# A change to a kernel

A Trainium2 kernel in raw Bass. Each change is traced through the code before it is run; then its result is given, and at the end why.

## The inputs

From the reference program:

~~~python
kernel_name = 'mk_macaron_d1_jaxref_r8_6294f9'
~~~

The reference program's inputs, by name, type and shape:

~~~text
L0_attn_u: float32 [2, 1024, 512]
L0_attn_Lambda_ri: float32 [64, 2]
L0_attn_p_ri: float32 [64, 2]
L0_attn_q_ri: float32 [64, 2]
L0_attn_Vc_ri: float32 [64, 64, 2]
L0_attn_Ct_ri: float32 [1, 64, 2]
L0_attn_Bp: float32 [64, 1]
L0_attn_D: float32 [1]
L0_attn_log_step: float32 [1]
L0_ffn_gate_q: int32 [1376, 512]
L0_ffn_gate_scale: float32 [1376]
L0_ffn_gate_A: float32 [512, 32]
L0_ffn_gate_B: float32 [32, 1376]
L0_ffn_up_q: int32 [1376, 512]
L0_ffn_up_scale: float32 [1376]
L0_ffn_up_A: float32 [512, 32]
L0_ffn_up_B: float32 [32, 1376]
L0_ffn_down_q: int32 [512, 1376]
L0_ffn_down_scale: float32 [512]
L0_ffn_down_A: float32 [1376, 32]
L0_ffn_down_B: float32 [32, 512]
~~~

## The kernel

This version passes the check below. Parts that the changes do not touch are left out, as marked.

~~~python
from contextlib import ExitStack
import concourse.bass as bass
from concourse import mybir
ALU = mybir.AluOpType
ACT = mybir.ActivationFunctionType
F32, F16, I32 = mybir.dt.float32, mybir.dt.float16, mybir.dt.int32
P = 128
Q_ZERO, Q_STEP, LR_SCALE, EPS = 7.5, 0.005, 0.02, 1e-5
Z_SCALE = 2.0 ** 9
A_SCALE = B_SCALE = 2.0 ** 8
P_SCALE = 2.0 ** 4
H_SCALE = 2.0 ** 2
# ... lines 13 to 15 left out
def s4_macaron(nc, x_d, state_d, step_d, gq_d, uq_d, dq_d, scales_d, ds_d, a_d, b_d, da_d, db_d,
               omega_d, opk_d, tab_d, out_d):
    T, H = x_d.shape
    I = gq_d.shape[1]
    R = b_d.shape[0] // 4
    NS = state_d.shape[0]
    KH = H // P
    M = -(-I // P)
    LAST = I - (M - 1) * P
    SUBS = T // P
    TILES = T // 512
    N2 = 2 * TILES
    TS = 4
    L = H
    HH = H // 2
    HALF = HH + 2 * R
    rows = [P] * (M - 1) + [LAST]
# ... lines 33 to 39 stand in the diff
    def uses(n, m):
        return n * (EVEN if m % 2 == 0 else ODD) + m // 2
    def block(n, m):
# ... lines 43 to 45 left out
    with ExitStack() as ctx:
        def sb(name, shape, dt=F32):
            return ctx.enter_context(nc.sbuf_tensor(name, shape, dt))
        def sem(name):
            return ctx.enter_context(nc.semaphore(name))
        pair = [ctx.enter_context(nc.psum_tensor(f"banks{2 * i}_{2 * i + 1}", [P, 2, 512], F32)) for i in range(4)]
        bank = [pair[i // 2][:, i % 2, :] for i in range(8)]
        gate_bank, up_bank = (bank[0], bank[2]), (bank[1], bank[3])
# ... lines 54 to 61 left out
        gw, uw = w[:, GATE1:GATE1 + KH, :], w[:, UP1:UP1 + KH, :]
        dw = sb("dw", [P, M, H + 2 * R], F16)
        a_w = sb("a_w", [P, KH, 4 * R], F16)
# ... lines 65 to 69 left out
        xT_all = sb("xT", [P, 14 * HH])
        zs_all = sb("zs", [P, 7 * HH])
        z16_all = sb("z16", [P, 14 * HH])
# ... lines 73 to 75 left out
        PT = sb("PT", [P, 2, 512], F16)
# ... lines 77 to 105 left out
        cs = sb("cs", [P, KH, 8])
# ... lines 107 to 109 left out
        fold = sb("fold", [P, 6, 2])
# ... lines 111 to 127 left out
        xT = view(xT_all, 0, P, 2, 14, HH, dt=F16)
        zs = view(zs_all, 0, P, 7, HH)
        z16 = view(z16_all, 0, P, 2, 2, 7, HH, dt=F16)
        xT_plain = view(xT_all, 0, P, 2, KH, 512, dt=F16)
        zs_plain = view(zs_all, 0, P, 2, H)
        z16_plain = view(z16_all, 0, P, TS, 2, H, dt=F16)
# ... lines 134 to 146 left out
        DQ = 7
# ... lines 148 to 153 left out
        tab = view(ring, 0, P, 2, 2, L)
        k_row, k_pad = view(ring, 4352, 1, L), view(ring, 5120, 1, 2, P + L, dt=F16)
# ... lines 156 to 160 left out
        toep16, dsum = view(ring, 5760, P, 2, L, dt=F16), view(ring, 6656, P, H)
        s_x = [sem(f"x_sub{j}_loaded") for j in range(TS)]
        s_xrest = [sem(f"x_rest_part{c}_loaded") for c in range(2)]
# ... lines 164 to 173 left out
        s_released = sem("transpose_released")
# ... lines 175 to 179 left out
        s_dcast = sem("down_cast")
# ... lines 181 to 187 left out
        s_dw = sem("low_rank_down_ready")
# ... lines 189 to 194 left out
        s_exp = sem("s4_step_exp")
        s_res = sem("s4_resolvents_ready")
        s_vzero = sem("s4_vectors_cleared")
# ... lines 198 to 203 stand in the diff
        s_pad = sem("s4_kernel_row_split")
        s_kscale = sem("s4_kernel_scale_everywhere")
        s_toep = sem("s4_toeplitz_ready")
        class Ffn:
            def __init__(self):
# ... lines 209 to 212 left out
                self.agg, self.var, self.rstd = s("ln_aggregated"), s("ln_var"), s("ln_rstd")
                self.zs, self.zhi, self.z16 = s("zs"), s("z_hi"), s("z16")
                self.z_d, self.z_t = s("z_differences"), s("z_sums")
                self.zq_hi, self.zq_lo = s("z_quarters_hi"), s("z_quarters_lo")
                self.tp0, self.xT0 = s("first_x_transposed"), [s(f"first_xT{j}_ready") for j in range(4)]
                self.xT = [s(f"xT_sub{j}_ready") for j in range(4)]
# ... lines 219 to 225 left out
                self.g_mm, self.gl_mm, self.u_mm, self.ul_mm = s("g_mm"), s("gl_mm"), s("u_mm"), s("ul_mm")
# ... lines 227 to 233 left out
                self.dl_mm, self.dsum, self.x_out = s("dl_mm"), s("dsum"), s("x_updated")
# ... lines 235 to 243 left out
        def conv_group(n):
            return n - CONV_IN if 0 <= n - CONV_IN < TILES else None
# ... lines 246 to 254 left out
        def _(sp):
# ... lines 256 to 266 left out
            sp.dma_start(X[:, TS:2 * TS, :], x_v[:, TS:2 * TS, :]).then_inc(s_xrest[0], 16)
# ... lines 268 to 270 left out
            for part, (m0, m1) in zip(dq_early, ((0, 4), (4, DQ))):
# ... lines 272 to 282 left out
            sp.dma_start(X[:, 2 * TS:SUBS, :], x_v[:, 2 * TS:SUBS, :]).then_inc(s_xrest[1], 16)
            sp.wait_ge(s_gcast, len(CHUNKS))
            sp.dma_start(dq_late[:, 0:M - 1 - DQ, :],
                         dq_d[DQ * P:(M - 1) * P, :].rearrange("(m p) h -> p m h", p=P)).then_inc(s_dq[1], 16)
            sp.dma_start(dq_late[0:LAST, M - 1 - DQ, :], dq_d[(M - 1) * P:I, :]).then_inc(s_dq[1], 16)
# ... lines 288 to 292 left out
            def p_transpose(n, i):
# ... lines 294 to 297 left out
                else:
                    sp.wait_ge(f.lr_up, block(n, 0))
# ... lines 300 to 312 stand in the diff
                sp.sem_inc(s_released, 1)
                sp.dma_start(xT[:, a, :, j * P:(j + 1) * P],
                             z16[:, j, a, :, :].rearrange("p s h -> p (s h)"), transpose=True)\
# ... lines 316 to 333 left out
            for n in range(N2):
                c = conv_group(n)
# ... lines 336 to 347 stand in the diff
                    quarter_transpose(n + 1, 0, 1)
                    if c is not None:
# ... lines 350 to 354 left out
                if n + 1 < N2:
                    for i in range(TS):
                        p_transpose(n + 1, i)
                if n == 0:
                    sp.wait_ge(s_dcast, M)
                    for k in range(2):
                        for c in range(2):
# ... lines 362 to 368 stand in the diff
            stores(N2 - 1)
            sp.wait_ge(s_out, 16 * SUBS)
        @block_.gpsimd
        def _(pool):
# ... lines 373 to 379 left out
            def ln_rstd(n, *order):
                for i in order:
                    k = n * TS + i
                    after(pool, f.zs, k - TS + 1)
                    pool.wait_ge(f.var, k + 1)
                    pool.tensor_tensor(rstd[:, i, :], veps[:, i, :], minus_half[:, 0:1], ALU.pow)\
                        .then_inc(f.rstd, 1)
# ... lines 387 to 392 left out
            def link(ins):
                steps[0] += 1
                ins.then_inc(s_kp, 1)
                pool.wait_ge(s_kp, steps[0])
# ... lines 397 to 442 left out
            def z_low(n, j, half):
                q, ops = 2 * (n - FAST) + j, (slice(0, 4), slice(4, 7))[half]
                pool.wait_ge(f.zq_hi, 4 * q + 3 + half)
                pool.tensor_tensor(z16[:, j, 1, ops, :], zs[:, ops, :], z16[:, j, 0, ops, :], ALU.subtract)\
                    .then_inc(f.zq_lo, 1)
            ln_rstd(0, 0, 1, 2)
            pool.wait_ge(s_ahi, 2)
            pool.tensor_tensor(a_w[:, :, 2 * R:4 * R], a_raw, a_w[:, :, 0:2 * R], ALU.subtract).then_inc(s_aw, 1)
            ln_rstd(0, 3)
            cast_gate(0)
            cast_gate(1)
            for g, wb in enumerate((gb_w, ub_w)):
                pool.wait_ge(s_lrb[1][g], 16)
                pool.tensor_scalar(wb[:, b_parts[1]], b_raw[:, g, b_parts[1]], B_SCALE, 0.0, ALU.mult, ALU.add)\
# ... lines 457 to 482 stand in the diff
                    conv_rstds(c)
                if more:
                    ln_rstd(n + 1, 0, 1)
                for m in range(M - 1):
                    h_split(n, m)
                    if more and m == 4:
                        z_low(n + 1, 0, 0)
                        ln_rstd(n + 1, 2)
                    if more and m == 5:
                        z_low(n + 1, 0, 1)
                        ln_rstd(n + 1, 3)
# ... lines 494 to 497 left out
                if more:
                    z_low(n + 1, 1, 0)
                    z_low(n + 1, 1, 1)
# ... lines 501 to 503 left out
        def _(act):
# ... lines 505 to 510 left out
            def p_high(n, i):
# ... lines 512 to 520 left out
                for slot, part in ((0, 0), (3, 0), (2, 1)):
                    last = nc.scalar.activation(
# ... lines 523 to 525 left out
                last.then_inc(f.p_hi, 1)
            def p_out(j):
                act.wait_ge(f.p_t0, j + 1)
                nc.scalar.activation(PT[:, :, j * P:(j + 1) * P],
                                     bank[7][:, 0:P].bitcast(F16).rearrange("p (a t) -> p a t", a=2),
                                     ACT.Copy).then_inc(f.PT0, 1)
            def pd_high(n, j):
# ... lines 533 to 535 left out
                for slot, col in ((0, 0), (3, 0), (2, R)):
                    last = nc.scalar.activation(pd_stack[:, j % 2, slot, :], acc(j)[:, 1, HH + col:HH + col + R],
                                                ACT.Copy, scale=1.0 / (H_SCALE * A_SCALE))
                last.then_inc(f.pd_hi, 1)
            def pd_copy(n, j):
                act.wait_ge(f.pd_t, n * TS + j + 1)
                after(act, f.dl_mm, n * TS + j)
                nc.scalar.activation(PdT[:, j * P:(j + 1) * P], aux_banks(n)[0][:, 0:P // 2].bitcast(F16), ACT.Copy)\
                    .then_inc(f.pd_out, 1)
            def x_out(j, k, bank_t):
                act.wait_ge(f.tp0, k + 1)
                nc.scalar.activation(xT_plain[:, :, :, j * P:(j + 1) * P],
                                     bank[bank_t][:, :].bitcast(F16).rearrange("p (a k t) -> p a k t", a=2, k=KH),
                                     ACT.Copy).then_inc(f.xT0[j], 1)
            def scaled(accum, g, m):
                return nc.scalar.activation(accum, accum, ACT.Copy, scale=scales[0:rows[m], g, m:m + 1])
            def h_high(n, m):
                b, r = m % 2, rows[m]
                act.wait_ge(f.h[b], uses(n, m) + 1)
                nc.scalar.activation(hT[0:r, m, 0, :], h32[0:r, b, :], ACT.Copy).then_inc(f.hhi[b], 1)
# ... lines 556 to 567 left out
            def z_high(n, j, i):
                q, k = 2 * (n - FAST) + j, n * TS + 2 * j + 2
                ops = (slice(1, 3), slice(3, 5), slice(0, 1), slice(5, 7))[i]
# ... lines 571 to 578 stand in the diff
                    act.wait_ge(f.z_d, q + 1)
                else:
                    act.wait_ge(f.z_t, 2 * q + 2)
                nc.scalar.activation(z16[:, j, 0, ops, :], zs[:, ops, :], ACT.Copy).then_inc(f.zq_hi, 1)
# ... lines 583 to 587 left out
            def conv_high(i):
# ... lines 589 to 591 left out
                nc.scalar.activation(cz16[:, q, 0, :], czs[:, i % 2, :], ACT.Copy).then_inc(c_zhi, 1)
            def plain_blocks(n):
                for m in range(M):
# ... lines 595 to 599 left out
                    act.wait_ge(f.u_mm, n * M + m + 1)
                    scaled(up_bank[b][0:r, :], 1, m).then_inc(f.tu[b], 1)
                    if m:
                        h_high(n, m - 1)
                    if n == 0 and m == 0:
                        p_out(2)
# ... lines 606 to 613 stand in the diff
                    sums = bank[4 * s + 3][0:r, 0:HH]
                    act.wait_ge(f.p1, k + 1)
                    after(act, f.up_s, k - 1)
                    if m == 1:
                        act.wait_ge(f.x_out, n * TS)
                    nc.scalar.activation(t_up[s][0:r, 0, :], sums, ACT.Copy, scale=scales[0:r, 1, m:m + 1])\
# ... lines 620 to 622 left out
                    nc.scalar.activation(t_gate[s][0:r, 1, :], bank[4 * s + 1][0:r, 0:HH], ACT.Copy,
                                         scale=scales[0:r, 0, m:m + 1]).then_inc(f.t5, 1)
                    act.wait_ge(f.p6, k + 1)
                    nc.scalar.activation(t_up[s][0:r, 1, :], sums, ACT.Copy, scale=scales[0:r, 1, m:m + 1])\
# ... lines 627 to 629 left out
                    if n + 1 < N2 and 3 <= m <= 6:
                        z_high(n + 1, 0, m - 3)
                    if c is not None and m in (1, 7, 9):
                        conv_norm(c * TS + m // 3 - (m == 7) * 1 - (m == 9) * 1)
                    if c is not None and m in (6, 8, 10):
                        conv_high(c * TS + (m - 6) // 2)
                    act.wait_ge(f.p7, k + 1)
# ... lines 637 to 643 stand in the diff
                    fast_blocks(n, c)
                if more and n >= FAST:
                    for i in range(4):
                        z_high(n + 1, 1, i)
# ... lines 648 to 653 stand in the diff
                    conv_norm(c * TS + 3)
                    conv_high(c * TS + 3)
                pd_high(n, 0)
                pd_high(n, 1)
                pd_copy(n, 0)
                if more:
# ... lines 660 to 666 stand in the diff
                pd_high(n, 2)
                pd_copy(n, 2)
                if more:
# ... lines 670 to 672 left out
                if more:
                    p_high(n + 1, 3)
            def z_first_high(j):
                act.wait_ge(f.zs, j + 1)
                nc.scalar.activation(z16_plain[:, j, 0, :], zs_plain[:, j % 2, :], ACT.Copy).then_inc(f.zhi, 1)
            def low_rank_a_high():
                act.wait_ge(s_lr, 16)
                nc.scalar.activation(a_w[:, :, 0:2 * R], a_raw, ACT.Copy, scale=A_SCALE).then_inc(s_ahi, 1)
                nc.scalar.activation(a_raw, a_raw, ACT.Copy, scale=A_SCALE).then_inc(s_ahi, 1)
            def cast_up(c):
                act.wait_ge(s_q[c], 32)
                cols = slice(CHUNKS[c][0] * P, min(CHUNKS[c][1] * P, I))
                nc.scalar.activation(uw[:, :, cols], up_raw[c], ACT.Copy, bias=-Q_ZERO)\
                    .then_inc(s_ucast, 1)
            def low_rank_b_high(g):
                wb, cols = (gb_w, ub_w)[g], b_parts[0]
                act.wait_ge(s_lrb[0][g], 16)
                nc.scalar.activation(wb[:, cols], b_raw[:, g, cols], ACT.Copy, scale=B_SCALE).then_inc(s_bhi[g], 1)
# ... lines 691 to 708 left out
            for n in range(N2):
                tile(n)
        @block_.vector
        def _(dve):
            V = nc.vector
            def ln_stats(n, *order):
                for i in order:
                    k, s = n * TS + i, (n * TS + sub(n, i)) % SUBS
                    if n >= TILES:
                        dve.wait_ge(c_out, s + 1)
                    V.bn_stats(stats[:, :], X[:, s, :])
                    dve.drain()
                    V.bn_aggr(meanvar[:, i, :], stats[:, :]).then_inc(f.agg, 1)
                    dve.wait_ge(f.agg, k + 1)
                    V.tensor_scalar(veps[:, i, :], meanvar[:, i, 1:2], EPS, 1.0 / Z_SCALE ** 2,
                                    ALU.add, ALU.mult).then_inc(f.var, 1)
            def ln_scale(n, j):
                b, k = j % 2, n * TS + j
                after(dve, f.z16, k - 1)
# ... lines 728 to 746 stand in the diff
                              bank[bank_t][:, :].bitcast(F16).rearrange("p (a k t) -> p a k t", a=2, k=KH))\
                    .then_inc(f.xT0[j], 1)
            def z_apply(n, j):
                q = 2 * (n - FAST) + j
                after(dve, f.zq_lo, 2 * q)
                for i, ops in ((2 * j, slice(B11, B21 + 1)), (2 * j + 1, slice(0, 2))):
                    k, s = n * TS + i, (n * TS + sub(n, i)) % SUBS
                    dve.wait_ge(f.rstd, k + 1)
                    V.tensor_scalar(zs[:, ops, :], X[:, s, :].rearrange("p (c h) -> p c h", c=2),
                                    meanvar[:, i, 0:1], rstd[:, i, :], ALU.subtract, ALU.mult).then_inc(f.zs, 1)
            def z_differences(n, j):
                q = 2 * (n - FAST) + j
                dve.wait_ge(f.zs, n * TS + 2 * j + 2)
                V.tensor_tensor(zs[:, T1:T1 + 2, :], zs[:, 0:2, :], zs[:, B11:B21 + 1, :], ALU.subtract)\
                    .then_inc(f.z_d, 1)
                dve.wait_ge(f.z_d, q + 1)
                V.tensor_tensor(zs[:, T4, :], zs[:, T1, :], zs[:, T4, :], ALU.subtract).then_inc(f.z_t, 1)
            def z_sums(n, j):
                q = 2 * (n - FAST) + j
                dve.wait_ge(f.z_t, 2 * q + 1)
                V.tensor_tensor(zs[:, T2, :], zs[:, B22, :], zs[:, T1, :], ALU.subtract)
                V.tensor_tensor(zs[:, T3, :], zs[:, B22, :], zs[:, T3, :], ALU.subtract).then_inc(f.z_t, 1)
            def z_step(n, m):
                if m in (0, 1):
                    ln_stats(n, m)
                elif m in (5, 6):
                    ln_stats(n, m - 3)
                elif m in (2, 8):
                    z_apply(n, m // 8)
                elif m in (3, 9):
                    z_differences(n, m // 9)
                elif m in (4, 10):
                    z_sums(n, m // 10)
# ... lines 780 to 822 left out
            def down_read(n, j):
                b, k = j % 2, n * TS + j
                dve.wait_ge(f.d_mm[b], n * 2 + j // 2 + 1)
                after(dve, f.dsum, k - 1)
# ... lines 827 to 829 left out
            def down_add(n, j):
# ... lines 831 to 835 left out
                V.scalar_tensor_tensor(dsum[:, :], aux_banks(n)[1][:, :], 0.5 * LR_SCALE / B_SCALE,
                                       dtmp[:, b, :], ALU.mult, ALU.add).then_inc(f.dsum, 1)
                dve.wait_ge(f.dsum, k + 1)
                V.tensor_tensor(X[:, s, :], X[:, s, :], dsum[:, :], ALU.add).then_inc(f.x_out, 1)
                if n < TILES and j < 3:
                    conv_stats(n, j)
            def conv_stats(n, j):
                s = n * TS + j
                dve.wait_ge(f.x_out, s + 1)
                V.bn_stats(c_stats[:, :], X[:, s, :])
                dve.drain()
                V.bn_aggr(c_meanvar[:, :], c_stats[:, :]).then_inc(c_agg, 1)
                dve.wait_ge(c_agg, s + 1)
                V.tensor_scalar(c_nmean[:, s:s + 1], c_meanvar[:, 0:1], -1.0, None, ALU.mult)
                V.tensor_scalar(c_veps[:, s:s + 1], c_meanvar[:, 1:2], EPS, 1.0 / Z_SCALE ** 2,
                                ALU.add, ALU.mult).then_inc(c_var, 1)
            def plain_blocks(n):
# ... lines 853 to 890 stand in the diff
                    if n + 1 < N2:
                        z_step(n + 1, m)
                    if m == 7 and n - 1 < TILES:
                        conv_stats(n - 1, 3)
                    if m:
# ... lines 896 to 921 stand in the diff
                if n == 0:
                    weight_sum(2, 0, 1)
                if s4:
                    s4_row_scale()
                if c is not None:
                    conv_add(c * TS)
# ... lines 928 to 950 stand in the diff
                V.scalar_tensor_tensor(wb[last, cols], b_raw[last, g, cols], B_SCALE, wb[last, cols],
                                       ALU.mult, ALU.subtract).then_inc(s_bw, 1)
            def down_b():
                dve.wait_ge(s_lrd, 48)
                last = slice(3 * R, 4 * R)
                V.tensor_scalar(d_scale[:, :], d_scale[:, :], 0.5 * Q_STEP / H_SCALE, None, ALU.mult)
                V.tensor_scalar(db_w[:, :], db_raw, B_SCALE, None, ALU.mult).then_inc(s_dhi, 1)
                dve.wait_ge(s_dhi, 1)
                V.scalar_tensor_tensor(db_w[last, :], db_raw[last, :], B_SCALE, db_w[last, :],
                                       ALU.mult, ALU.subtract)
            def down_a():
                V.tensor_scalar(dw[:, :, H:H + R], da_raw, A_SCALE, None, ALU.mult).then_inc(s_dhi, 1)
                dve.wait_ge(s_dhi, 2)
                V.scalar_tensor_tensor(dw[:, :, H + R:H + 2 * R], da_raw, A_SCALE, dw[:, :, H:H + R],
                                       ALU.mult, ALU.subtract).then_inc(s_dw, 1)
            steps = [0]
            def link(ins):
                steps[0] += 1
                ins.then_inc(s_k, 1)
                dve.wait_ge(s_k, steps[0])
            def s4_b_copy():
                dve.wait_ge(s_bmm, 1)
                V.tensor_copy(rr[:, :, 0], bank[4][:, 0:2]).then_inc(s_bread, 1)
            def s4_vectors():
# ... lines 975 to 977 left out
                link(V.tensor_copy(rr[:, :, 1], pv))
                for i in range(2):
                    lr, li = lv[:, i, 0:1], lv[:, i, 1:2]
                    V.tensor_scalar(vt[:, 0, :], rr[:, 1, :], li, None, ALU.mult)
                    link(V.tensor_scalar(vt[:, 1, :], rr[:, 0, :], li, None, ALU.mult))
                    V.scalar_tensor_tensor(wv[:, 2 * i:2 * i + 2], rr[:, 0, :], lr, vt[:, 0, :],
                                           ALU.mult, ALU.add)
                    link(V.scalar_tensor_tensor(wv[:, 4 + 2 * i:6 + 2 * i], rr[:, 1, :], lr, vt[:, 1, :],
# ... lines 986 to 994 left out
            def weight_sum(i, *halves):
                out, a, b, op = ((S1, GATE1, GATE2, ALU.add), (S3, UP1, GATE1, ALU.subtract),
                                 (S2, S1, UP1, ALU.subtract), (S4, UP2, S2, ALU.subtract))[i]
                for k in halves:
                    if i == 0 and k == 0:
                        dve.wait_ge(s_gcast, len(CHUNKS))
                        dve.wait_ge(s_ucast, len(CHUNKS))
                    after(dve, s_wsum, (0, 0, 2, 6)[i])
                    V.tensor_tensor(w[:, out + k, :], w[:, a + k, :], w[:, b + k, :], op).then_inc(s_wsum, 1)
            def product(o, ar, ai, br, bi):
# ... lines 1005 to 1007 left out
                link(V.tensor_tensor(cw[:, 15, :], ai, br, ALU.mult))
                V.tensor_tensor(cw[:, o, :], cw[:, 12, :], cw[:, 13, :], ALU.subtract)
                link(V.tensor_tensor(cw[:, o + 1, :], cw[:, 14, :], cw[:, 15, :], ALU.add))
            def s4_sums(part):
                if part == 0:
# ... lines 1013 to 1020 stand in the diff
                else:
                    product(4, opk[:, 0, :], opk[:, 1, :], cs[:, :, 3], cs[:, :, 7])
                    link(V.tensor_scalar(cw[:, 4, :], cw[:, 4, :], 1.0, None, ALU.add))
            def s4_roots(part):
                if part == 0:
                    V.tensor_tensor(cw[:, 6, :], cw[:, 4, :], cw[:, 4, :], ALU.mult)
                    link(V.tensor_tensor(cw[:, 7, :], cw[:, 5, :], cw[:, 5, :], ALU.mult))
                    link(V.tensor_tensor(cw[:, 6, :], cw[:, 6, :], cw[:, 7, :], ALU.add))
                    link(V.reciprocal(cw[:, 7, :], cw[:, 6, :]))
                    V.tensor_tensor(cw[:, 8, :], cw[:, 4, :], cw[:, 7, :], ALU.mult)
                    link(V.scalar_tensor_tensor(cw[:, 9, :], cw[:, 5, :], -1.0, cw[:, 7, :],
                                                ALU.mult, ALU.mult))
                else:
                    product(10, cw[:, 2, :], cw[:, 3, :], cw[:, 8, :], cw[:, 9, :])
                    V.tensor_tensor(cw[:, 0, :], cs[:, :, 0], cw[:, 10, :], ALU.subtract)
                    link(V.tensor_tensor(cw[:, 1, :], cs[:, :, 4], cw[:, 11, :], ALU.subtract))
                    link(V.tensor_scalar(cw[:, 2:4, :], cw[:, 0:2, :], 2.0 / (L * Z_SCALE), None, ALU.mult))
            def s4_fold():
                lo, hi, one = slice(0, 2), slice(2, 4), paired[:, :]
                V.tensor_tensor(fold[:, 0, :], cw[:, 2, hi], one, ALU.mult)
                link(V.tensor_tensor(fold[:, 1, :], cw[:, 3, hi], cw[:, 3, lo], ALU.subtract))
                V.tensor_tensor(fold[:, 2, :], cw[:, 2, hi], fold[:, 0, :], ALU.subtract)
                link(V.tensor_tensor(fold[:, 3, :], fold[:, 1, :], one, ALU.mult))
                V.tensor_tensor(fold[:, 4, :], cw[:, 2, lo], fold[:, 0, :], ALU.add)
                V.tensor_tensor(fold[:, 5, :], fold[:, 3, :], fold[:, 2, :], ALU.add).then_inc(s_fold, 1)
                link(V.tensor_scalar(d_first[:, :], step_in[0:1, 1:2], 1.0 / Z_SCALE, None, ALU.mult))
            def s4_row_scale():
                dve.wait_ge(s_rcopy, 1)
                link(V.tensor_tensor(k_row[:, 0:1], k_row[:, 0:1], d_first[:, :], ALU.add))
                link(V.tensor_reduce(k_row_scale[:, 0:1], k_row, mybir.AxisListType.X, ALU.max,
                                     apply_absolute_value=True))
                link(V.tensor_scalar(k_row_scale[:, 1:2], k_row_scale[:, 0:1], 1e-30, 2.0 ** -13, ALU.max, ALU.mult))
                link(V.reciprocal(k_row_scale[:, 2:3], k_row_scale[:, 1:2]))
            def s4_row_split():
                link(V.tensor_scalar(k_row, k_row, k_row_scale[:, 2:3], None, ALU.mult))
                V.tensor_copy(k_pad[:, 0, P:P + L], k_row).then_inc(s_pad, 1)
                dve.wait_ge(s_pad, 2)
                V.tensor_tensor(k_pad[:, 1, P:P + L], k_row, k_pad[:, 0, P:P + L], ALU.subtract).then_inc(s_pad, 1)
# ... lines 1059 to 1082 left out
            ln_scale(0, 3)
            ln_low(0, 2)
            ln_low(0, 3)
# ... lines 1086 to 1097 left out
            for n in range(N2):
                tile(n)
        @block_.tensor
        def _(pe):
            mm = nc.tensor.matmul
            def x_transpose(j, k, bank_t):
                pe.wait_ge(f.z16, k + 1)
                if k >= 2:
                    pe.wait_ge(f.xT0[k - 2], 1)
                dst = bank[bank_t][:, :].bitcast(F16).rearrange("p (a k t) -> p a k t", a=2, k=KH)
                for a in range(2):
                    for c in range(KH):
                        last = nc.tensor.transpose(dst[:, a, c, :], z16_plain[:, j, a, c * P:(c + 1) * P],
                                                   ident16[:, :])
                last.then_inc(f.tp0, 1)
            def p_product(n, i):
# ... lines 1114 to 1121 stand in the diff
                    pe.wait_ge(f.p_stack, i - 2 if n == 0 else n * TS + i)
                def sums(out, terms):
                    for t, (x, c) in enumerate(terms):
                        last = mm(p_bank(n, i)[:, out * 4 * R:(out + 1) * 4 * R], x, a_w[:, c, :], start=(t == 0),
                                  stop=(t == len(terms) - 1))
                    return last
                def half(op, c):
                    return [(xT[:, a, 2 * op + k, s % 2 * P:(s % 2 + 1) * P], c + k) for k in range(2) for a in range(2)]
                if n < FAST:
                    last = sums(0, [(xT_plain[:, a, c, s * P:(s + 1) * P], c) for c in range(KH) for a in range(2)])
                elif i % 2 == 0:
                    sums(0, half(B11, 0))
                    last = sums(1, half(B21, 2))
                else:
                    last = sums(2, half(T1, 0) + half(B22, 2))
                last.then_inc(f.p_mm, 1)
            def p_transpose(j):
                pe.wait_ge(f.p_stack, j + 1)
                after(pe, f.PT0, j)
                for g in range(2):
                    last = nc.tensor.transpose(bank[7][:, g * P // 2:(g + 1) * P // 2].bitcast(F16),
                                               p_stack[:, j % 2, g, :, :].rearrange("p a r -> p (a r)"), ident16[:, :])
                last.then_inc(f.p_t0, 1)
            def h_ready(n, m):
                if m == 0:
                    for last in (M - 4, M - 5):
                        pe.wait_ge(f.hlo[last % 2], uses(n, last) + 1)
                if m >= M - 3:
                    pe.wait_ge(f.hlo[m % 2], uses(n, m) + 1)
            def down_pass(n, j, c, blocks):
# ... lines 1152 to 1158 left out
                for m in blocks:
                    if j == 0 and c == 0:
                        h_ready(n, m)
                        if n == 0:
                            pe.wait_ge(s_dcast, m + 1)
                    for a in range(2):
                        last = mm(acc(j)[:, 1 - c, 0:width], hT[0:rows[m], m, a, j * P:(j + 1) * P],
                                  dw[0:rows[m], m, src], start=(m == 0 and a == 0),
                                  stop=(m == M - 1 and a == 1))
                if blocks[-1] == M - 1:
                    last.then_inc((f.pd_mm, f.d_mm[j % 2])[c], 1)
# ... lines 1170 to 1182 left out
            def low_rank(n, g, m):
# ... lines 1184 to 1198 left out
                else:
                    sums, ready, done = ((gate_sums(m), f.gate_s, f.lr_gate), (up_sums(m), f.up_s, f.lr_up))[g]
                    pe.wait_ge(ready, block(n, m) + 1)
                    for c in range(2):
                        last = mm(sums[:, c, :], wb[:, cols], PT[:, g, c * HH:(c + 1) * HH], start=False, stop=True,
                                  skip_group_check=True)
                    last.then_inc(done, 1)
            def product(n, g, m):
# ... lines 1207 to 1215 left out
                for c in range(KH):
                    for a in range(2):
                        last = mm(dst[0:r, :], wg[:, c, cols], xT_plain[:, a, c, :],
                                  start=(c == 0 and a == 0), stop=(c == KH - 1 and a == 1))
                last.then_inc(done, 1)
# ... lines 1221 to 1234 left out
            def part(m, dst, blocks, op, first, ks=(0, 1)):
                r, cols = rows[m], slice(m * P, m * P + rows[m])
                for k in ks:
                    for a in range(2):
                        last = mm(dst[0:r, 0:HH], w[:, blocks + k, cols], xT[:, a, 2 * op + k, :],
                                  start=(first and k == 0 and a == 0), stop=(k == 1 and a == 1),
                                  skip_group_check=True)
                return last
            def fast_blocks(n):
                c = conv_group(n - 1)
                for m in range(M):
                    s, k = m % 2, block(n, m)
                    up_1, up_2, gate_1, gate_2 = bank[4 * s:4 * s + 4]
                    if m == 0:
                        for j in range(2):
                            pe.wait_ge(f.xTq[j], 32 * (n - FAST + 1))
# ... lines 1251 to 1263 stand in the diff
                    pe.wait_ge(f.h[s], uses(n, m))
                    part(m, up_2, S1, T1, True).then_inc(f.p5, 1)
                    pe.wait_ge(f.t11, k + 1)
                    part(m, gate_2, S2, T2, False).then_inc(f.p6, 1)
                    if m == 0:
                        pe.wait_ge(f.dsum, n * TS)
# ... lines 1270 to 1275 left out
                    pe.wait_ge(f.t5, k + 1)
                    part(m, up_2, S4, B22, False).then_inc(f.p3, 1)
# ... lines 1278 to 1284 stand in the diff
                EARLY, LATE, ALL = range(0, M - 2), range(M - 2, M), range(M)
                down_pass(n, 0, 0, EARLY)
# ... lines 1287 to 1296 left out
                if more:
# ... lines 1298 to 1301 left out
                if s4:
# ... lines 1303 to 1306 left out
                if more:
# ... lines 1308 to 1320 left out
                if more:
# ... lines 1322 to 1325 left out
                if more:
# ... lines 1327 to 1332 left out
            def state_b():
                pe.wait_ge(s_kin, 128)
                for v in range(2):
                    last = mm(bank[4][:, v:v + 1], vct[:, v, :], bp, start=True, stop=True)
                last.then_inc(s_bmm, 1)
            def cauchy():
# ... lines 1339 to 1341 left out
                for k in range(2):
                    cols, at = slice(16 * k, 16 * k + 16), slice(k * P, (k + 1) * P)
                    mm(bank[7][:, cols], res[:, 0, at], w1[:, :], start=True, stop=False)
                    last = mm(bank[7][:, cols], res[:, 1, at], w2[:, :], start=False, stop=True)
                last.then_inc(s_cauchy, 1)
            def kernel_row():
                pe.wait_ge(s_fold, 1)
# ... lines 1349 to 1355 stand in the diff
                q, c = i % TS, i // TS
                pe.wait_ge(c_zT[q], 16 * (c + 1))
                pe.wait_ge(s_toep, 32)
                after(pe, c_out, i - 1)
                for k in range(KH):
                    for a, t in (0, 0), (1, 0), (0, 1):
                        last = mm(c_bank[q][:, k * P:L], czT[:, q, a, k, :], toep16[:, t, 0:L - k * P],
                                  start=(k == 0 and a == 0 and t == 0), stop=(k == KH - 1 and t == 1))
                last.then_inc(c_mm, 1)
            pe.wait_ge(s_ident, 2)
            def warm(count):
                for _ in range(count):
                    mm(bank[7][:, P:2 * P], ident16[:, :], ident16[:, :], start=True, stop=True)
            def first_products(j):
                pe.wait_ge(f.xT0[j], 1)
                cols = slice(j * P, (j + 1) * P)
                for g, wg in enumerate((gw, uw)):
                    pe.wait_ge((s_gcast, s_ucast)[g], 1)
                    for c in range(KH):
                        for a in range(2):
                            last = mm(bank[g][:, cols], wg[:, c, 0:P], xT_plain[:, a, c, cols],
                                      start=(j == 0 and c == 0 and a == 0), stop=(c == KH - 1 and a == 1),
                                      skip_group_check=True)
                    if j == TS - 1:
                        last.then_inc((f.g_mm, f.u_mm)[g], 1)
# ... lines 1381 to 1401 left out
def kernel(**inputs):
# ... lines 1403 to 1407 left out
    H = a["L0_attn_u"].shape[-1]
    I = a["L0_ffn_gate_q"].shape[0]
    M = -(-I // P)
# ... lines 1411 to 1414 left out
    down_a = _np.zeros((M * P, a["L0_ffn_down_A"].shape[1]), a["L0_ffn_down_A"].dtype)
    down_a[:I] = a["L0_ffn_down_A"]
    down_a = down_a.reshape(M, P, -1).transpose(1, 0, 2)
# ... lines 1418 to 1425 left out
    tab = _np.stack([_np.cos(angle), _np.sin(angle)]).astype(_np.float32)
# ... lines 1427 to 1435 left out
        ("down_a", down_a), ("down_b", _np.tile(a["L0_ffn_down_B"], (4, 1))),
# ... lines 1437 to 1450 left out
~~~

## The check

Each version is built for the chip and then run in the instruction-level simulator with its race detector on. The run must end, and the outputs must be finite and agree with the reference within bounds. A version can fail by a data race, a semaphore race, a deadlock, NaN or inf, wrong values, a read of memory that it has not written, or a refusal by the build. The simulator fills memory that was never written with NaN and refuses most reads of bytes that still belong to an earlier tile.

## Change 1, to the kernel above

~~~diff
--- before.py
+++ after.py
@@ -33,7 +33,8 @@
     EVEN, ODD = (M + 1) // 2, M // 2
     x_v = x_d.rearrange("(s p) h -> p s h", p=P)
     out_v = out_d.rearrange("(s p) h -> p s h", p=P)
-    FAST = 2
+    FAST = 1
+    S4 = 1
     CONV_IN = 2
     T3, B22, B11, B21, T1, T4, T2 = range(7)
     UP1, UP2, GATE1, GATE2, S1, S2, S3, S4 = range(0, 16, 2)
@@ -198,6 +199,7 @@
         s_signs = sem("s4_signs_ready")
         s_vectors = sem("s4_vectors_ready")
         s_cauchy = sem("s4_cauchy_mm")
+        s_cread = sem("s4_cauchy_copied")
         s_fold = sem("s4_coefficients_folded")
         s_row = sem("s4_kernel_row_mm")
         s_rcopy = sem("s4_kernel_row_copied")
@@ -300,13 +302,6 @@
                 sp.sem_inc(s_released, 1)
                 sp.dma_start(PT[:, :, cols], p_stack[:, i % 2, :, :, :].rearrange("p g a r -> p (g a r)"),
                              transpose=True).then_inc(f.PT[i % 2], 16)
-            def x_transposes(n):
-                for j in range(TS):
-                    sp.wait_ge(f.z16, n * TS + j + 1)
-                    sp.sem_inc(s_released, 1)
-                    sp.dma_start(xT_plain[:, :, :, j * P:(j + 1) * P].rearrange("p a k t -> p (a k) t"),
-                                 z16_plain[:, j, :, :].rearrange("p a h -> p (a h)"), transpose=True)\
-                        .then_inc(f.xT[j], 16)
             def quarter_transpose(n, j, a):
                 q = 2 * (n - FAST) + j
                 sp.wait_ge((f.zq_hi, f.zq_lo)[a], (4, 2)[a] * (q + 1))
@@ -336,12 +331,10 @@
                 if c is not None:
                     conv_transpose(c * TS)
                     conv_transpose(c * TS + 1)
-                if n + 1 < FAST:
-                    sp.wait_ge(f.u_mm, (n + 1) * M)
-                    x_transposes(n + 1)
-                elif n + 1 < N2:
+                if n + 1 < N2:
                     if n < FAST:
                         sp.wait_ge(f.u_mm, (n + 1) * M)
+                        sp.wait_ge(s_dcast, DQ)
                     else:
                         sp.wait_ge(f.p7, block(n + 1, 0))
                     quarter_transpose(n + 1, 0, 0)
@@ -362,7 +355,7 @@
                             first = int(k == 0 and c == 1)
                             sp.dma_start(tab[first:P, c, k, :], tab_d[c, k * P + first:(k + 1) * P, :])                                .then_inc(s_tab, 16)
                     sp.dma_start(tab[0:1, 1, 0, :], tab_d[0, L // 2:L // 2 + 1, :]).then_inc(s_tab, 16)
-                if n + 1 == FAST:
+                if n == S4:
                     kernel_toeplitz()
                 if n > TILES:
                     stores(n - 1)
@@ -457,26 +450,22 @@
                     .then_inc(s_bhi[g], 1)
             for c in range(2, len(CHUNKS)):
                 cast_gate(c)
+            ln_rstd(1, 0, 1, 2, 3)
             for m in range(M):
                 if m == DQ:
-                    ln_rstd(1, 0, 1)
+                    z_low(1, 0, 0)
+                    z_low(1, 0, 1)
                 if m in (0, DQ):
                     pool.wait_ge(s_dq[m // DQ], 32)
                 pool.tensor_scalar(dw[0:rows[m], m, 0:H], dq_raw(m)[0:rows[m], :], -Q_ZERO, 1.0,
                                    ALU.add, ALU.mult).then_inc(s_dcast, 1)
-            ln_rstd(1, 2, 3)
             s4_norms()
             pool.memset(k_pad[:, :, 0:P], 0.0).then_inc(s_pad, 1)
             pool.memset(w1[:, :], 0.0).then_inc(s_vzero, 1)
             pool.memset(w2[:, :], 0.0).then_inc(s_vzero, 1)
             s4_resolvents()
-            ln_rstd(2, 0, 1)
-            z_low(2, 0, 0)
-            ln_rstd(2, 2)
-            z_low(2, 0, 1)
-            ln_rstd(2, 3)
-            z_low(2, 1, 0)
-            z_low(2, 1, 1)
+            z_low(1, 1, 0)
+            z_low(1, 1, 1)
             for n in range(FAST, N2):
                 more, c = n + 1 < N2, conv_group(n)
                 if c is not None:
@@ -571,8 +560,7 @@
                 if i == 0:
                     act.wait_ge(f.zs, k)
                     if n == FAST:
-                        for s in range(TS):
-                            act.wait_ge(f.xT[s], 16)
+                        act.wait_ge(f.tp0, TS)
                     else:
                         act.wait_ge(f.xTq[j], 32 * (n - FAST))
                 elif i == 1:
@@ -606,8 +594,8 @@
                         p_out(3)
                     if n == 0 and m in (2, 4):
                         cast_up(1 + m // 2)
-                    if n + 1 == FAST and 3 <= m <= 6:
-                        z_high(n + 1, 0, m - 3)
+                    if 4 <= m <= 7:
+                        z_high(n + 1, 0, m - 4)
             def fast_blocks(n, c):
                 for m in range(M):
                     s, r, k = m % 2, rows[m], block(n, m)
@@ -637,7 +625,7 @@
                     nc.scalar.activation(t_gate[s][0:r, 0, :], sums, ACT.Copy, scale=scales[0:r, 0, m:m + 1])\
                         .then_inc(f.t21, 1)
             def tile(n):
-                more, s4, c = n + 1 < N2, n + 1 == FAST, conv_group(n)
+                more, s4, c = n + 1 < N2, n == S4, conv_group(n)
                 if n < FAST:
                     plain_blocks(n)
                 else:
@@ -648,6 +636,7 @@
                 (gate_silu if n < FAST else sum_silu)(n, M - 1)
                 h_high(n, M - 1)
                 if n + 1 == FAST:
+                    act.wait_ge(s_dw, 1)
                     for i in range(4):
                         z_high(n + 1, 1, i)
                 if c is not None:
@@ -660,7 +649,7 @@
                     p_high(n + 1, 0)
                 if s4:
                     act.wait_ge(s_row, 1)
-                    nc.scalar.activation(k_row, bank[0][0:1, :], ACT.Copy).then_inc(s_rcopy, 1)
+                    nc.scalar.activation(k_row, bank[3][0:1, :], ACT.Copy).then_inc(s_rcopy, 1)
                 pd_copy(n, 1)
                 if more:
                     p_high(n + 1, 1)
@@ -728,19 +717,10 @@
                 dve.wait_ge(f.rstd, k + 1)
                 V.tensor_scalar(zs_plain[:, b, :], X[:, k % SUBS, :], meanvar[:, j, 0:1], rstd[:, j, :],
                                 ALU.subtract, ALU.mult).then_inc(f.zs, 1)
-            def ln_high(n, j):
-                dve.wait_ge(f.zs, n * TS + j + 1)
-                if n == 1:
-                    dve.wait_ge(f.tp0, j + 1)
-                V.tensor_copy(z16_plain[:, j, 0, :], zs_plain[:, j % 2, :]).then_inc(f.zhi, 1)
             def ln_low(n, j):
                 dve.wait_ge(f.zhi, n * TS + j + 1)
                 V.tensor_tensor(z16_plain[:, j, 1, :], zs_plain[:, j % 2, :], z16_plain[:, j, 0, :], ALU.subtract)\
                     .then_inc(f.z16, 1)
-            def ln_apply(n, j):
-                ln_scale(n, j)
-                ln_high(n, j)
-                ln_low(n, j)
             def x_out(j, k, bank_t):
                 dve.wait_ge(f.tp0, k + 1)
                 V.tensor_copy(xT_plain[:, :, :, j * P:(j + 1) * P],
@@ -853,38 +833,30 @@
                 for m in range(M):
                     dve.wait_ge(f.ul_mm, n * M + m + 1)
                     h_product(n, m, up_bank[m % 2][0:rows[m], :])
-                    if n == 0:
-                        if m == 2:
-                            dve.wait_ge(s_xrest[0], 16)
-                        if m in (2, 3):
-                            ln_stats(1, 2 * m - 4, 2 * m - 3)
-                        if m == 4:
-                            down_b()
-                        if m in (5, 6, 7, 8):
-                            ln_apply(1, m - 5)
-                        if m == 9:
-                            down_a()
-                            weight_sum(0, 0, 1)
-                        if m == 10:
-                            weight_sum(1, 0, 1)
-                    else:
-                        if m == 0:
-                            dve.wait_ge(s_xrest[1], 16)
-                        z_step(n + 1, m)
-                        if m == 7:
-                            conv_stats(n - 1, 3)
-                        if m in (0, 1, 2):
-                            s4_sums(m)
-                        if m in (3, 4):
-                            s4_roots(m - 3)
-                        if m == 5:
-                            s4_fold()
-                        if m in (2, 4):
-                            weight_sum(3, (m - 2) // 2)
+                    if m == 2:
+                        dve.wait_ge(s_xrest[0], 16)
+                    if m in (2, 3, 4):
+                        ln_stats(1, *((0, 1), (2,), (3,))[m - 2])
+                    if m in (3, 9):
+                        z_apply(1, m // 9)
+                    if m in (4, 10):
+                        z_differences(1, m // 10)
+                    if m == 5:
+                        z_sums(1, 0)
+                    if m in (5, 7):
+                        weight_sum(0, m // 7)
+                    if m == 6:
+                        down_b()
+                    if m == 7:
+                        down_a()
+                    if m == 8:
+                        weight_sum(1, 0, 1)
                     if m < M - 1:
                         h_low(n, m)
             def fast_blocks(n):
                 for m in range(M + 1):
+                    if n == S4 and m == 0:
+                        dve.wait_ge(s_xrest[1], 16)
                     if m:
                         up_scaled(n, m - 1)
                         gate_scaled(n, m - 1)
@@ -896,26 +868,29 @@
                         dve.wait_ge(f.lr_up, block(n, m - 1) + 1)
                         h_product(n, m - 1, up_sums(m - 1))
             def tile(n):
-                more, s4, c = n + 1 < N2, n + 1 == FAST, conv_group(n)
+                more, s4, c = n + 1 < N2, n == S4, conv_group(n)
                 (plain_blocks if n < FAST else fast_blocks)(n)
                 h_low(n, M - 1)
                 if n == 0:
+                    z_sums(1, 1)
                     s4_inverse()
                     s4_b_copy()
                     s4_vectors()
-                fast = more and n + 1 >= FAST
+                if s4:
+                    s4_sums(2)
+                    s4_roots(0)
+                    s4_roots(1)
+                    s4_fold()
                 pd_split(n, 0)
                 down_read(n, 0)
                 pd_split(n, 1)
-                if fast:
+                if more:
                     p_sum(n + 1, 0)
-                if more:
                     p_split(n + 1, 0)
                 down_read(n, 1)
                 down_add(n, 0)
-                if fast:
+                if more:
                     p_sum(n + 1, 1)
-                if more:
                     p_split(n + 1, 1)
                 pd_split(n, 2)
                 down_add(n, 1)
@@ -928,23 +903,26 @@
                     conv_add(c * TS + 1)
                 down_read(n, 2)
                 down_add(n, 2)
+                if n == 0:
+                    weight_sum(3, 0, 1)
                 if c is not None:
                     conv_add(c * TS + 2)
-                if fast:
+                if more:
                     p_sum(n + 1, 2)
-                if more:
                     p_split(n + 1, 2)
                 pd_split(n, 3)
                 if c is not None:
                     conv_add(c * TS + 3)
                 if s4:
                     s4_row_split()
-                if fast:
+                if more:
                     p_sum(n + 1, 3)
-                if more:
                     p_split(n + 1, 3)
                 down_read(n, 3)
                 down_add(n, 3)
+                if n == 0:
+                    s4_sums(0)
+                    s4_sums(1)
             def low_rank_b(part, g):
                 wb, last, cols = (gb_w, ub_w)[g], slice(3 * R, 4 * R), b_parts[part]
                 dve.wait_ge(s_bhi[g], part + 1)
@@ -1013,8 +991,10 @@
                     dve.wait_ge(s_kin, 128)
                     V.tensor_scalar(opk[:, 1, 2:4], opk[:, 1, 2:4], -1.0, None, ALU.mult)
                     dve.wait_ge(s_cauchy, 1)
-                    link(V.tensor_copy(cs[:, :, :].rearrange("p (h k) c -> p h k c", h=2),
-                                       bank[7][:, 0:8 * KH].rearrange("p (k h c) -> p h k c", k=2, h=2)))
+                    V.tensor_copy(cs[:, :, :].rearrange("p (h k) c -> p h k c", h=2),
+                                  bank[7][:, 0:8 * KH].rearrange("p (k h c) -> p h k c", k=2, h=2))\
+                        .then_inc(s_cread, 1)
+                    dve.wait_ge(s_cread, 1)
                     product(0, cs[:, :, 1], cs[:, :, 5], cs[:, :, 2], cs[:, :, 6])
                 elif part == 1:
                     product(2, opk[:, 0, :], opk[:, 1, :], cw[:, 0, :], cw[:, 1, :])
@@ -1114,8 +1094,6 @@
                 s = sub(n, i)
                 if n == 0:
                     pe.wait_ge(f.xT0[i], 1)
-                elif n < FAST:
-                    pe.wait_ge(f.xT[i], n * 16)
                 else:
                     pe.wait_ge(f.xTq[i // 2], (n - FAST + 1) * 32)
                 if not (n == 0 and i < 3):
@@ -1251,13 +1229,16 @@
                         pe.wait_ge(f.p_stack, (n + 1) * TS)
                         if n == FAST:
                             pe.wait_ge(s_wsum, 8)
+                            pe.wait_ge(f.dsum, n * TS)
+                        if n == S4 + 1:
                             pe.wait_ge(s_rcopy, 1)
-                            pe.wait_ge(f.dsum, n * TS)
                         if c is not None:
                             pe.wait_ge(c_out, (c + 1) * TS)
                     if m == 1:
                         for b in range(2):
                             pe.wait_ge(f.d_read[b], 2 * n)
+                        if n == 1:
+                            pe.wait_ge(s_cread, 1)
                     pe.wait_ge(f.silu[s], uses(n, m))
                     part(m, gate_2, UP1, B11, True).then_inc(f.p1, 1)
                     part(m, gate_1, GATE2, T4, True)
@@ -1278,7 +1259,7 @@
                     pe.wait_ge(f.t12, k + 1)
                     part(m, gate_2, S3, T3, False).then_inc(f.p7, 1)
             def tile(n):
-                more, s4, c = n + 1 < N2, n + 1 == FAST, conv_group(n)
+                more, s4, c = n + 1 < N2, n == S4, conv_group(n)
                 (plain_blocks if n < FAST else fast_blocks)(n)
                 if n == 0:
                     pe.wait_ge(s_dw, 1)
@@ -1349,7 +1330,7 @@
                 pe.wait_ge(s_tab, 80)
                 for k in range(2):
                     for c in range(2):
-                        last = mm(bank[0][0:1, :], fold[:, 4 + c, k:k + 1], tab[:, c, k, :],
+                        last = mm(bank[3][0:1, :], fold[:, 4 + c, k:k + 1], tab[:, c, k, :],
                                   start=(k == 0 and c == 0), stop=(k == 1 and c == 1))
                 last.then_inc(s_row, 1)
             def conv_product(i):
~~~

### Trace

**1. Diff inventory.**
- `FAST = 1`, new `S4 = 1`: only tile 0 is plain, and FAST-based counts shift.
- New semaphore `s_cread`.
- SP: `x_transposes` goes. The first quarter transpose gains `s_dcast >= DQ`. Toeplitz is keyed to `n == S4`.
- Pool: `ln_rstd(1,...)` goes before the down casts, `z_low(1,0,*)` at m == 7, `z_low(1,1,*)` after the resolvents.
- ACT: `z_high` first gate becomes `tp0 >= 4`; j=0 runs at m 4..7; j=1 waits `s_dw`; `k_row` comes from bank 3.
- DVE: `ln_high` and `ln_apply` go. Tile 0 hosts `z_apply`, differences and sums. `down_b`, `down_a`, `weight_sum` and the S4 stages move.
- PE: the `f.xT` wait goes, `s_rcopy` moves to n == 2, `s_cread` is waited at n=1, m=1, and the kernel row goes to bank 3.

**2. Sizes.** The z-step indices and `(M - 1)` uses fit M = 11. `X[:, 2 * TS:SUBS]` needs SUBS above 8, so TILES is taken as 4 and N2 as 8. With KH = 4, H = 512 and HH = 256. `uses` does not depend on FAST. The body of `block` is left out; its uses fit (n - FAST) * 11 + m.

**3. Does the LN chain of tile 1 come round?** DVE at m=2 waits `s_xrest[0] >= 16`, then makes statistics 0 and 1 (`f.var` 5, 6). At m=3 it makes var 7, then `z_apply(1,0)` waits `f.rstd` 5 and 6. Pool makes those after its gate casts, which need only DMA data. Its `after(f.zs, 1..4)` is met by tile 0. Var 8 arrives at DVE m=4, so Pool is released into the down casts. No cycle.

**4. First quarter, j=0, q=0.** ACT at m=4 waits `f.zs >= 6`, given at DVE m=3. At m=5 it waits `z_d >= 1`, given at DVE m=4. At m=6 and 7 it needs `z_t >= 2`, given by differences at m=4 and sums at m=5. `zq_hi` reaches 4 at ACT m=7. Pool's `z_low(1,0,0)` waits 3 and `z_low(1,0,1)` waits 4; `zq_lo` becomes 2.

**5. Second quarter, q=1.** DVE m=9 waits `zq_lo >= 2`, which needs ACT m=7 and Pool's first seven casts. Neither needs DVE m=9. Differences at m=10 bring `z_t` to 3; `z_sums(1,1)` after the loop waits 3 and makes 4. ACT waits `zs >= 8`, then `z_d >= 2` and `z_t >= 4`. This closes too.

**6. Are old z16 and zs bytes still read?** `z16_plain` was read by PE transposes. `act.wait_ge(f.tp0, TS)` waits for all four, and each followed its `f.z16`. Pool's low write follows `zq_hi`, so it inherits that order. `zs_plain` was read by ACT's `z_first_high`, and `ln_low` waited `f.zhi`; its own read precedes `z_apply` on VectorE, with the `dve.drain()` in `ln_stats(1, ...)` between them. At q=1, `zq_lo >= 2` covers Pool and, through it, ACT.

**7. Overlays.** `z16` with j=0 ends at 7168 bytes, inside the 8192 of `z16_plain`. With j=1 it goes above, where a raw load may lie; `s_dw >= 1` comes from `down_a` and so also follows `down_b`. `xT` spans 14336 bytes against 8192 plain, leaving 6144, exactly three down blocks of 2048. The new `s_dcast >= 7` protects an early part placed there. For `zs`, differences at m=4 write slots 4 and 5, before `down_b` at m=6. If `db_raw` lay there it would be damaged. Its view is left out, so nothing printed shows that.

**8. Weight sums.** `weight_sum(0,0)` runs at m=5, no longer behind rstd values that Pool made after all casts. It still waits all of `s_gcast` and `s_ucast`. ACT issues its last up cast at m=4, so no cycle. Whether S1 overlays an early down load is left out. Later counts are 2 and 4, then 6 in the tail, then 8 after `down_add(0,2)`, which PE needs at tile 1. DVE makes 8 without waiting for the products of tile 1's `fast_blocks`.

**9. Transposes into xT.** SP waits `u_mm >= 11`, so the plain products have read `xT_plain`, then `zq_hi >= 4` and `zq_lo >= 2`. For j=1 they need 8 and 4. Pool makes lows 3 and 4 after `s4_resolvents`. DVE's inverse and vector steps stand before `pd_split` and before any use of tile 1's P products, so Pool is not held by them. `f.xTq[i // 2] >= 32` replaces the old wait for p products: two full transposes, as the Trainium skill's DMA page requires the full 16 each.

**10. Bank 7, the Cauchy sums.** DVE now copies them at the end of tile 0. The next fast user is m=1, `gate_2 = bank[7]`. PE waits `s_cread >= 1` there before `part(m, gate_2, UP1...)`; m=0 uses banks 0 to 3. DVE reaches the copy without tile 1. The new wait also orders `cs` before `product`, and `opk` before it on the same queue. `link` counts itself, so dropping one link shifts no constant.

**11. Resolvent algebra order.** Sums 0 and 1 run at the end of tile 0; sum 2, roots and fold run after `fast_blocks(1)`. No printed tile 1 line writes `cs`, `cw` or `opk`. `s_fold` precedes DVE's P work, so PE's kernel row can proceed.

**12. Is bank 3 free for the row?** At m=10, s=0, so bank 3 is `gate_2`. `s_fold` comes after DVE's last `h_product`, which needs the gate activation, so those reads are done. ACT then copies bank 3 and raises `s_rcopy`. PE's next block write there is n=2, m=0, behind `if n == S4 + 1: pe.wait_ge(s_rcopy, 1)`. The late `dsum` wait in m=0 shows that `bank[0]` could serve the fast tail, which explains the move. The definitions of `p_bank` and `aux_banks` are left out.

**13. Other transitions.** `z_step(2,0)` reads the third X group after `s_xrest[1] >= 16`. Pool's loop now begins at n=1 and supplies `ln_rstd(2,...)` and its lows in place of the removed calls. Conv still starts at n=2. `conv_stats(0,3)` is reached at fast n=1, m=7, by `n - 1 < TILES`. `kernel_toeplitz` stays at n=1. The tab load follows `s_dcast >= 11`; a fast scratch overlay on the ring would matter, but those definitions are left out.

**14. Numerics and operands.** Tile 1 now takes the seven-product path that later tiles already take, so extra fp16 error should stay of the same kind. The row matmul output is 512 fp32, one bank, at partition 0. No new operand breaks an engine rule.

**15. Weighing.** No printed chain forms a cycle or leaves an access open. The riskiest new access is PE's write of bank 7 in tile 1 against DVE's moved Cauchy copy, closed by `pe.wait_ge(s_cread, 1)`. The remaining doubt is a hidden overlay on zs, the sum slots or the ring, which would appear as a data race. The forecast is a pass.

Verdict before the run: it passes the check (chance of passing: 77 in 100).

### Result

The version deadlocked.

~~~text
DeadlockException: Deadlock detected!
simulate(): machine quiescent with 41 timeline(s) still parked — deadlock:
  core 0 I-1567: parked on SemWait { wait: SyncWait { sync_type: semaphore, id: 191, ant_name: Some("ffn_pd_transposed"), wait_mode: sem_ge_imm, wait_value: Some(10), wait_reg: None }, receive_overhead_ns: 4 }
  core 0 I-182: parked on SemWait { wait: SyncWait { sync_type: semaphore, id: 183, ant_name: Some("ffn_p_stack"), wait_mode: sem_ge_imm, wait_value: Some(14), wait_reg: None }, receive_overhead_ns: 0 }
  core 0 I-3473: parked on SemWait { wait: SyncWait { sync_type: semaphore, id: 181, ant_name: Some("ffn_p_mm"), wait_mode: sem_ge_imm, wait_value: Some(14), wait_reg: None }, receive_overhead_ns: 11 }
  core 0 I-617: parked on SemWait { wait: SyncWait { sync_type: semaphore, id: 159, ant_name: Some("ffn_ln_var"), wait_mode: sem_ge_imm, wait_value: Some(17), wait_reg: None }, receive_overhead_ns: 35 }
  core 0 I-6669: parked on SemWait { wait: SyncWait { sync_type: semaphore, id: 157, ant_name: Some("s4_toeplitz_ready"), wait_mode: sem_ge_imm, wait_value: Some(32), wait_reg: None }, receive_overhead_ns: 29 }
[cut]
~~~

## Trying a fix

The printed part of the message, which is cut, shows TensorE waiting for `s4_toeplitz_ready` (`s_toep`) to reach 32 before a convolution product. SP waits for `ffn_p_stack` at 14, which `p_transpose(3, 1)` fits, so it is already past n == 1, where `kernel_toeplitz()` belonged. The call never happened. The change adds `S4 = 1`, but a few lines below `UP1, UP2, GATE1, GATE2, S1, S2, S3, S4 = range(0, 16, 2)` rebinds `S4` to 14, and n stays below N2, taken as 8. So no engine runs its S4 stage, and the waits under `n == S4` and `n == S4 + 1` vanish too. The other parked engines follow from TensorE. The tile number needs a name of its own at all seven places. Renaming the weight slot instead could miss left-out uses.

~~~diff
--- before.py
+++ after.py
@@ -35,5 +35,5 @@
     out_v = out_d.rearrange("(s p) h -> p s h", p=P)
     FAST = 1
-    S4 = 1
+    S4_TILE = 1
     CONV_IN = 2
     T3, B22, B11, B21, T1, T4, T2 = range(7)
@@ -356,5 +356,5 @@
                             sp.dma_start(tab[first:P, c, k, :], tab_d[c, k * P + first:(k + 1) * P, :])                                .then_inc(s_tab, 16)
                     sp.dma_start(tab[0:1, 1, 0, :], tab_d[0, L // 2:L // 2 + 1, :]).then_inc(s_tab, 16)
-                if n == S4:
+                if n == S4_TILE:
                     kernel_toeplitz()
                 if n > TILES:
@@ -626,5 +626,5 @@
                         .then_inc(f.t21, 1)
             def tile(n):
-                more, s4, c = n + 1 < N2, n == S4, conv_group(n)
+                more, s4, c = n + 1 < N2, n == S4_TILE, conv_group(n)
                 if n < FAST:
                     plain_blocks(n)
@@ -856,5 +856,5 @@
             def fast_blocks(n):
                 for m in range(M + 1):
-                    if n == S4 and m == 0:
+                    if n == S4_TILE and m == 0:
                         dve.wait_ge(s_xrest[1], 16)
                     if m:
@@ -869,5 +869,5 @@
                         h_product(n, m - 1, up_sums(m - 1))
             def tile(n):
-                more, s4, c = n + 1 < N2, n == S4, conv_group(n)
+                more, s4, c = n + 1 < N2, n == S4_TILE, conv_group(n)
                 (plain_blocks if n < FAST else fast_blocks)(n)
                 h_low(n, M - 1)
@@ -1231,5 +1231,5 @@
                             pe.wait_ge(s_wsum, 8)
                             pe.wait_ge(f.dsum, n * TS)
-                        if n == S4 + 1:
+                        if n == S4_TILE + 1:
                             pe.wait_ge(s_rcopy, 1)
                         if c is not None:
@@ -1260,5 +1260,5 @@
                     part(m, gate_2, S3, T3, False).then_inc(f.p7, 1)
             def tile(n):
-                more, s4, c = n + 1 < N2, n == S4, conv_group(n)
+                more, s4, c = n + 1 < N2, n == S4_TILE, conv_group(n)
                 (plain_blocks if n < FAST else fast_blocks)(n)
                 if n == 0:
~~~

With `S4_TILE` kept at 1, tile 1 folds the coefficients, makes and copies the row, splits it and calls `kernel_toeplitz()`, so `s_toep` can reach 32. The waits on `s_xrest[1]` and `s_rcopy` return as well, while the weight slot stays 14. The risk is what the dead stages hid: `bank[3]` against left-out tail uses, and `tab`, `k_row` and `toep16` on the ring beside tile 1's fast scratch. The printed order of waits closes, so a pass is more likely. Chance of passing: 77 in 100.

The patched version passed the check.

The run confirms the cause and that the convolution now gets its Toeplitz data; the patched version was not run on a chip. The patch cures the fault and gives up no part of the change. "So no engine runs its S4 stage" goes too far: `s4_vectors`, `s4_sums(0)` and `s4_sums(1)` stand under `n == 0`, and Pool's `s4_resolvents()` under no tile test. The hunks for `s_xrest[1]` and `s_rcopy` were not tested alone.

## Why change 1 failed

Python gives a local name the value bound last, so every comparison of a tile number with that name tests for the later value. Before the change the S4 tile was selected by `n + 1 == FAST`, and `FAST` is bound once in the printed lines, so the tuple of weight slots could not touch it.

By Python's rebinding and the code's waits, a chip would wait for ever as well (not run); the Trainium skill's hang page lists unsatisfiable semaphore waits as a cause.

The trace in hindsight. Step 1 went wrong first: it listed `S4 = 1` as new and never compared it with `S1, S2, S3, S4 = range(0, 16, 2)`, printed as context in the same hunk. Its statement that "`s_rcopy` moves to n == 2" is false for the same reason.

Step 13 then said "`kernel_toeplitz` stays at n=1" and credited `s_xrest[1] >= 16` to the tile 2 statistics. Neither statement runs in tile 1 of the failing version, so those reads of `X` also lose their printed wait.

Step 11 placed sum 2, the roots and the fold after `fast_blocks(1)`, and said that `s_fold` precedes DVE's P work and frees the kernel row; none of these runs there. Step 12 said that ACT then copies bank 3 and raises `s_rcopy`, which stands under `if s4` and does not run, and it took `if n == S4 + 1` for n == 2. It tests for 15, so the protection of bank 3 claimed there was absent, though the row was not made either.

Step 15 said that no printed chain leaves an access open, although the wait before the `X` reads was gone, and forecast a pass. The hidden overlay that it doubted was not the cause, and the patched version passed with the S4 stages running. Evaluating the constants in order would have settled the case.

To carry over. When a change introduces a constant that selects a tile, search the whole scope for another binding of that name, tuple unpackings included, and evaluate each comparison with the last value bound. Then check that the increments behind every later wait are still issued.
